# A change to a kernel

A Trainium2 kernel in Tile. Each change is traced through the code before it is run; then its result is given, and at the end why.

## The inputs

From the reference program:

~~~python
kernel_name = 'mk_macaron_d2_jaxref_r8_5292e3'
~~~

The reference program's inputs, by name, type and shape:

~~~text
L0_attn_x: float32 [2, 512, 512]
L0_attn_norm_w: float32 [512]
L0_attn_in_proj_w: float32 [18560, 512]
L0_attn_conv_w: float32 [10240, 4]
L0_attn_conv_b: float32 [10240]
L0_attn_dt_bias: float32 [128]
L0_attn_A_log: float32 [128]
L0_attn_Dp: float32 [128]
L0_attn_gnorm_w: float32 [8192]
L0_attn_out_proj_w: float32 [512, 8192]
L0_ffn_w1: int32 [5504, 64]
L0_ffn_s1: float32 [11008]
L0_ffn_w2: int32 [5504, 64]
L0_ffn_s2: float32 [11008]
L0_ffn_w3: int32 [5504, 64]
L0_ffn_s3: float32 [11008]
L1_attn_Wq: float32 [512, 512]
L1_attn_Wk: float32 [128, 512]
L1_attn_Wv: float32 [128, 512]
L1_attn_Wo: float32 [512, 512]
L1_ffn_Wq: float32 [64, 512]
L1_ffn_Wr: float32 [48, 64]
L1_ffn_aux_keys: float32 [128, 64]
L1_ffn_aux_values: float32 [128, 512]
L1_ffn_Wvd: float32 [32, 512]
L1_ffn_Wvu: float32 [512, 32]
L1_ffn_Wu1: float32 [128, 512]
L1_ffn_bu1: float32 [128]
L1_ffn_Wu2: float32 [1, 128]
L1_ffn_bu2: float32 [1]
L1_ffn_gate_w1: float32 []
L1_ffn_gate_bias: float32 []
L1_ffn_log_rel: float32 [128]
~~~

## The kernel

This version passes the check below. Parts that the changes do not touch are left out, as marked.

~~~python
from contextlib import ExitStack, contextmanager
import numpy as np
import concourse.bacc as bacc
import concourse.bass as bass
import concourse.tile as tile
from concourse import mybir
from concourse.bass_utils import run_bass_kernel_spmd as run_spmd
F32 = mybir.dt.float32
BF16 = mybir.dt.bfloat16
F32R = mybir.dt.float32r
I32 = mybir.dt.int32
AF = mybir.ActivationFunctionType
ALU = mybir.AluOpType
AX = mybir.AxisListType
P = 128
NB, S, D = 2, 512, 512
NT = NB * S // P
NC = S // P
KD = D // P
# ... lines 20 to 24 left out
    tiles = [(k[4 * i : 4 * i + 4], [(n, 0, P)]) for n, k in enumerate(kinds) for i in range(2)]
# ... lines 26 to 33 left out
NH, HP, NG = 128, 64, 8
# ... lines 35 to 40 left out
class Step:
    def __init__(self, g, b, q):
        self.g, self.b, self.q = g, b, q
        self.ct = g * PAIRS + q
        self.h0 = 2 * self.ct
        self.n = f"{self.ct}_{b}"
    def after(self):
        g, b = divmod(NB * self.g + self.b + 1, NB)
        return (g, b) if g < NG else None
class Memory:
    def __init__(self, k, n, pool, work):
        self.k, self.nc, self.n, self.pool, self.work = k, k.nc, n, pool, work
        self.hT, self.start, self.turn = k.norm_parts(f"m{n}", self.half, lazy=True)
        self.steps = k.norm_steps
        self.mv, self.rstd = k.norm_values
# ... lines 56 to 62 stand in the diff
    def half(self, t, h):
        x = self.k.x[t]
        self.nc.vector.scalar_tensor_tensor(
            out=x, in0=h, scalar=0.5, in1=x, op0=ALU.mult, op1=ALU.add
        )
        return h
    def spread(self):
        nc, n, lv = self.nc, self.n, self.u
# ... lines 71 to 79 stand in the diff
        )
        nc.vector.reciprocal(tot, tot)
        nc.vector.tensor_scalar(
            out=lv, in0=lv, scalar1=tot, scalar2=0.5, op0=ALU.mult, op1=ALU.mult
        )
    def learn(self, b):
        nc, n, m = self.nc, self.n, self.m
        pz = self.k.ps("dd", [P, S], f"pmz{n}_{b}")
        for k in range(KD):
            nc.tensor.matmul(
                pz, lhsT=m["m_wu1"][:, k, :], rhs=self.hT[b][:, k, :],
                start=k == 0, stop=k == KD - 1,
            )
        z, th = self.work("acc", f"mz{n}_{b}"), self.work("th", f"mt{n}_{b}")
        nc.scalar.activation(z, pz, AF.Identity, bias=m["m_cols"][:, 0:1])
        self.th[b] = z, th
    def gelu(self, b):
        nc, (z, th) = self.nc, self.th[b]
        nc.vector.tensor_tensor(out=th, in0=z, in1=z, op=ALU.mult)
        nc.vector.tensor_scalar(
            out=th, in0=th, scalar1=0.044715, scalar2=1.0, op0=ALU.mult, op1=ALU.add
        )
        nc.vector.tensor_tensor(out=th, in0=th, in1=z, op=ALU.mult)
        nc.scalar.activation(th, th, AF.Tanh, scale=float(np.sqrt(2.0 / np.pi)))
    def learned(self, b):
        nc, n, m = self.nc, self.n, self.m
        z, th = self.th.pop(b)
# ... lines 107 to 113 stand in the diff
                start=True, stop=True,
# ... lines 115 to 123 stand in the diff
                start=k == 0, stop=k == KD - 1,
            )
        q = self.q[b] = self.work("q", f"mq{n}_{b}")[:BOT]
# ... lines 127 to 133 stand in the diff
    def score(self, b, c):
        nc, n, m = self.nc, self.n, self.m
        t = b * NC + c
        cs = slice(c * P, (c + 1) * P)
        ps = self.k.ps("y", [P, 2, NSLOT], f"psc{n}_{t}")
        nc.tensor.matmul(ps[:, 0, :], lhsT=self.rq[b][:, cs], rhs=m["rk"], start=True, stop=True)
        nc.tensor.matmul(ps[:, 1, :], lhsT=self.q[b][:, cs], rhs=m["m_keys"], start=True, stop=True)
        sc, at, rest = (
            self.pool.tile([P, NSLOT], F32, tag=x, name=f"{x}{n}_{t}", bufs=1 + (x == "at"))
            for x in ("sc", "at", "rest")
        )
        for i, (dst, size) in enumerate(((sc, RDIM), (at, BOT))):
            nc.vector.scalar_tensor_tensor(
                out=dst, in0=ps[:, i, :], scalar=1.0 / float(np.sqrt(size)), in1=m["rel"],
                op0=ALU.mult, op1=ALU.add,
            )
        top = self.pool.tile([P, 8], F32, tag="top", name=f"top{n}_{t}", bufs=2)
        nc.vector.max(out=top, in_=sc)
        nc.vector.match_replace(out=rest, in_to_replace=top, in_values=sc, imm_value=-3e38)
        nc.vector.tensor_tensor(out=rest, in0=rest, in1=sc, op=ALU.is_equal)
        nc.vector.scalar_tensor_tensor(
            out=at, in0=rest, scalar=-BIG, in1=at, op0=ALU.mult, op1=ALU.add
        )
        nc.vector.tensor_reduce(out=top[:, 0:1], in_=at, axis=AX.X, op=ALU.max, negate=True)
        nc.scalar.activation(
            at, at, AF.Exp, bias=top[:, 0:1], accum_out=self.sums[:, t : t + 1]
        )
        self.at[t] = at
    def weight(self, b, c):
# ... lines 163 to 208 stand in the diff
        nc = self.nc
        self.const = ctx.enter_context(tc.tile_pool(name="const", bufs=1))
        self.xpool = ctx.enter_context(tc.tile_pool(name="xpool", bufs=1))
        self.dram = ctx.enter_context(
            tc.tile_pool(name="scratch", bufs=1, space=bass.MemoryType.DRAM)
        )
        masks = self.const.tile([P, 4, P], F32, name="masks")
        nc.sync.dma_start(out=masks, in_=a["masks"])
        self.ident = masks[:, 0, :]
        self.upper = masks[:, 1, :]
        self.below = masks[:, 2, :]
        self.ones = masks[:, 3, :]
        self.eps = self.const.tile([P, 2], F32, name="eps")
        nc.vector.memset(self.eps[:, 0:1], EPS)
        nc.vector.memset(self.eps[:, 1:2], 4.0 * EPS)
        self.npool = ctx.enter_context(tc.tile_pool(name="npool", bufs=1))
        self.x = [
            self.xpool.tile([P, D], F32, name=f"x{t}", tag=f"x{t}") for t in range(NT)
# ... lines 227 to 233 left out
    def ssm_const(self):
# ... lines 235 to 237 left out
        ):
            self.sc = pool
            self.small = pool.tile([P, 80 * 5 + 2 * NPT + KD], F32, name="small")
            self.later = pool.tile([P, S], F32, name="later")
            self.bias = pool.tile([P, 2, NH], F32, name="bias")
# ... lines 243 to 260 left out
    def ps(self, tag, shape, name):
        if tag not in self.psum:
            tag = "s"
        return self.psum[tag].tile(shape, F32, tag=tag, name=name)
# ... lines 265 to 268 left out
    def w2(self, src, name):
        t = self.w2pool.tile([P, D], F32, tag="w2", name=name)
        self.nc.sync.dma_start(out=t, in_=src)
        return t
    def norm_parts(self, tag, each=None, gain=None, lazy=False):
        nc, pool = self.nc, self.npool
        mv = pool.tile([P, NT, 2], F32, tag="mv", name=f"mv_{tag}", bufs=2)
        rstd = pool.tile([P, NT], F32, tag="rstd", name=f"rstd_{tag}", bufs=2)
        new = lambda b: self.xpool.tile([P, KD, S], F32, tag=f"hT{b}", name=f"hT{b}_{tag}")
        hT = [None if lazy else new(b) for b in range(NB)]
# ... lines 279 to 284 left out
        def root(t, to):
            nc.scalar.activation(
                rstd[:, t:to], mv[:, t:to, 1], AF.Sqrt, bias=self.eps[:, 0:1]
            )
        def centre(t):
            r = rstd[:, t : t + 1]
            h = pool.tile([P, D], F32, tag="h", name=f"h_{tag}{t}", bufs=3)
            nc.vector.tensor_scalar(
                out=h, in0=self.x[t], scalar1=mv[:, t, 0:1], scalar2=r,
                op0=ALU.subtract, op1=ALU.mult,
            )
            done[t] = h if each is None else each(t, h)
        def start(t):
# ... lines 298 to 300 left out
            nc.vector.reciprocal(r, r)
            centre(t)
        def over(t, to):
            nc.vector.reciprocal(rstd[:, t:to], rstd[:, t:to])
        self.norm_steps = stats, root, over, centre
        def turn(t, bank="tr"):
            h = done.pop(t)
            pt = self.ps(bank, [P, KD, P], f"hps_{tag}{t}")
            for k in range(KD):
                nc.tensor.transpose(pt[:, k, :], h[:, k * P : (k + 1) * P], self.ident)
            c = t % NC
            if hT[t // NC] is None:
                hT[t // NC] = new(t // NC)
            dst = hT[t // NC][:, :, c * P : (c + 1) * P]
            if gain is None:
                nc.scalar.copy(dst, pt)
            else:
                nc.vector.tensor_tensor(
                    out=dst, in0=pt, in1=gain.unsqueeze(2).to_broadcast([P, KD, P]), op=ALU.mult
# ... lines 320 to 335 left out
    def unpack_in(self, pool, which, ht):
# ... lines 337 to 340 left out
        sc = pool.tile([P, KD, P], F32, tag="sc", name=f"sc{which}_{ht}", bufs=3)
        for half in range(2):
            rows = slice(half * 64, half * 64 + 64)
            nc.sync.dma_start(out=wi[rows], in_=q)
            nc.sync.dma_start(out=sc[rows], in_=s[half].partition_broadcast(64))
# ... lines 346 to 349 left out
        nc.vector.tensor_tensor(out=wt, in0=wi, in1=sc, op=ALU.mult)
        return wt
    def unpack_out(self, pool, ht):
        nc = self.nc
        wi = pool.tile([P, D], I32, tag="wi", name=f"wi2_{ht}", bufs=3)
        sc = pool.tile([P, D], F32, tag="sc", name=f"sc2_{ht}", bufs=3)
        nc.sync.dma_start(out=wi, in_=self.a["q2"][ht])
        for qd in range(4):
            rows = slice(qd * 32, qd * 32 + 32)
            nc.sync.dma_start(
                out=sc[rows], in_=self.a["s2"][ht, qd].partition_broadcast(32)
# ... lines 361 to 367 left out
        wt = self.w2pool.tile([P, D], F32, tag="w2", name=f"w2_{ht}")
        nc.vector.tensor_tensor(out=wt, in0=wi, in1=sc, op=ALU.mult)
        return wt
    def ffn_norm(self, n):
        hT, _, turn = self.norm_parts(f"f{n}")
        return hT, self.norm_steps, turn
    def ffn(self, n, then=None, during=None):
# ... lines 375 to 379 left out
        def weight(which, ht):
            if first:
                t = (
                    self.unpack_out(pool, ht)
                    if which == 2
                    else self.unpack_in(pool, which, ht)
                )
                keep = self.dram.tile(
                    list(t.shape), F32, name=f"keep{which}_{ht}", tag=f"k{which}_{ht}"
                )
                keeps.append((keep, t))
                self.kept[which, ht] = keep
                return t
            load = self.w2 if which == 2 else self.w
            return load(self.kept[which, ht], f"wk{which}_{ht}")
# ... lines 395 to 400 left out
        def product(dst, w, x, start=True, stop=True):
            for k in range(2):
                nc.tensor.matmul(
                    dst, lhsT=w[:, k, :], rhs=x[:, k, :],
                    start=start and k == 0, stop=stop and k == 1, skip_group_check=True,
                )
        def sums(ht):
            w1, w3 = weight(1, ht), weight(3, ht)
            lo, hi = slice(0, 2), slice(2, 4)
            if ht:
# ... lines 411 to 414 left out
                tt(s[:, lo], w3[:, lo], w3[:, hi], ALU.add)
                tt(s[:, hi], s[:, lo], w1[:, lo], ALU.subtract)
                tt(u[:, hi], w1[:, lo], w3[:, lo], ALU.subtract)
                tt(u[:, lo], w1[:, hi], s[:, hi], ALU.subtract)
# ... lines 419 to 429 left out
        def gated(g, a):
            th = self.early.tile([P, S], F32, tag="th", name="th", bufs=2)
            nc.scalar.activation(th, a, AF.Tanh, scale=0.5)
            nc.vector.scalar_tensor_tensor(
                out=g, in0=th, scalar=1.0, in1=a, op0=ALU.add, op1=ALU.mult
            )
        def begin(ht):
            w1, w3, s, u = ws[ht]
            g = act[ht]
            x, r2, r7 = st[ht] = tuple(
                self.ps(tag, [P, S], f"f{tag}{n}_{ht}") for tag in ("mm", "dd", "y")
            )
            product(x, w1[:, :2], hT[0][:, :2], stop=False)
            nc.scalar.copy(g[:, 0, :], x)
            product(r2, w1[:, 2:], hT[0][:, 2:])
        def begun(ht):
            g = act[ht]
            tt(g[:, 0, :], st[ht][1], g[:, 0, :], ALU.add)
        def middle(ht):
# ... lines 449 to 451 left out
            product(x, s[:, 2:], T[1], start=False, stop=False)
            nc.scalar.copy(u2, x)
            product(r7, v[:, 2:], T[2], stop=False)
            product(x, s[:, :2], T[0], start=False, stop=False)
            nc.scalar.copy(u4, x)
            gated(act[ht][:, 0, :], act[ht][:, 0, :])
            tt(u4, r7, u4, ALU.add)
            st[ht] = x, r7, u2, u4
        def end(ht):
            w1, w3, s, u = ws.pop(ht)
            x, r7, u2, u4 = st.pop(ht)
            g = act[ht]
            product(x, u[:, :2], hT[1][:, 2:], start=False)
            product(r7, w3[:, 2:], T[3], start=False)
            gated(g[:, 1, :], x)
            tt(g[:, 1, :], g[:, 1, :], u4, ALU.mult)
            tt(u2, r7, u2, ALU.add)
            tt(g[:, 0, :], g[:, 0, :], u2, ALU.mult)
        with tc.tile_pool(name=f"ffn{n}", bufs=2) as pool, self.in_order():
            act = [
                pool.tile([P, NB, S], F32, tag=f"act{ht}", name=f"act{n}_{ht}", bufs=1)
# ... lines 473 to 478 left out
            U = [
                self.early.tile([P, 2, S], F32, tag=x, name=f"U{n}_{x}") for x in ("end", "whole")
# ... lines 481 to 496 left out
            sums(0)
            if first:
                self.load(1)
            p0 = banks(0, "mm" if first else "y", "dd" if first else "y")
            plain(0, 0, 0, *p0)
            if not first:
                plain(0, 0, 1, *p0)
                sums(1)
            for t in range(NC, NT):
# ... lines 506 to 511 left out
            over(NT - 1, NT)
            centre(NT - 1)
            if not first:
                begin(1)
            for t in range(NC + 1, NT):
# ... lines 517 to 521 left out
            p1 = banks(1, "mm", "dd")
            for i in range(2):
                plain(0, 1, i, *p1)
            tt(T[0], hT[1][:, :2], hT[0][:, :2], ALU.subtract)
            tt(T[1], hT[1][:, 2:], T[0], ALU.subtract)
            if first:
                sums(1)
            tt(T[2], hT[1][:, 2:], hT[1][:, :2], ALU.subtract)
            tt(T[3], hT[0][:, 2:], T[1], ALU.subtract)
# ... lines 531 to 533 left out
            w2.append(weight(2, 0))
            for ht in range(1, NHT):
# ... lines 536 to 538 left out
                if ht > 1:
                    end(ht - 1)
                keep()
                if ht + 1 < NHT:
                    sums(ht + 1)
                middle(ht)
                w2.append(weight(2, ht))
            keep()
            end(NHT - 1)
            parts = then() if then is not None else None
            if parts is not None:
                hT, start, turn = parts
            for t in range(NT):
                b, c = divmod(t, NC)
                po = self.ps("mm", [P, D], f"fo{n}_{t}")
                for ht in range(NHT):
                    nc.tensor.matmul(
                        po, lhsT=act[ht][:, b, c * P : (c + 1) * P], rhs=w2[ht],
                        start=ht == 0, stop=ht == NHT - 1,
                    )
                    if parts is not None:
                        during(t, ht, hT)
                if parts is not None and t > 0:
                    turn(t - 1)
                nc.vector.scalar_tensor_tensor(
                    out=self.x[t], in0=po, scalar=0.25, in1=self.x[t],
                    op0=ALU.mult, op1=ALU.add,
                )
                if parts is not None and t < NT - 1:
# ... lines 568 to 572 left out
    def ssm(self, hT, start, turn):
        tc, nc = self.tc, self.nc
        self.hT, self.start, self.turn = hT, start, turn
        with ExitStack() as ctx:
            self.sp = ctx.enter_context(tc.tile_pool(name="ssm", bufs=1))
            ctx.enter_context(self.banks("psum_s", tr=1, po=4, dd=1, mm=1, y=1))
            ctx.enter_context(self.in_order())
            self.steps = [
                Step(g, b, q) for g in range(NG) for b in range(NB) for q in range(PAIRS)
# ... lines 582 to 585 left out
    def ssm_norm(self):
# ... lines 587 to 589 left out
        nc.sync.dma_start(out=self.bias, in_=a["ssm_rows"].partition_broadcast(P))
# ... lines 591 to 596 left out
        ms = self.sc.tile([P, NT], F32, name="ms")
        def each(t, h):
            nc.gpsimd.tensor_tensor(out=self.x[t], in0=self.x[t], in1=h, op=ALU.add)
            sq = self.sc.tile([P, D], F32, tag="sqn", name=f"sqn{t}", bufs=2)
            m = ms[:, t : t + 1]
            nc.scalar.activation(sq, h, AF.Square, accum_out=m)
            nc.scalar.activation(m, m, AF.Sqrt, bias=self.eps[:, 0:1], scale=1.0 / D)
            nc.vector.reciprocal(m, m)
# ... lines 605 to 607 left out
    def dt_z(self, b):
        nc, (z, e, o) = self.nc, self.zeo
        bs = slice(b * NC, (b + 1) * NC)
# ... lines 611 to 617 left out
        nc.vector.tensor_tensor(
            out=z[:, bs, :], in0=pz, in1=self.bias[:, 0:1, :].to_broadcast([P, NC, NH]), op=ALU.add
        )
    def dt_exp(self, b):
        nc, (z, e, o) = self.nc, self.zeo
        bs = slice(b * NC, (b + 1) * NC)
        nc.scalar.activation(e[:, bs, :], z[:, bs, :], AF.Abs)
        nc.scalar.activation(e[:, bs, :], e[:, bs, :], AF.Exp, scale=-1.0)
    def dt_one(self, b):
        nc, (z, e, o) = self.nc, self.zeo
        bs = slice(b * NC, (b + 1) * NC)
        nc.vector.tensor_scalar(
            out=o[:, bs, :], in0=e[:, bs, :], scalar1=1.0, scalar2=None, op0=ALU.add
        )
    def dt_log(self, b):
        nc = self.nc
        bs = slice(b * NC, (b + 1) * NC)
        z, e, o = (v[:, bs, :] for v in self.zeo)
        nc.scalar.activation(self.dt[:, bs, :], o, AF.Ln)
        nc.vector.scalar_tensor_tensor(
            out=e, in0=o, scalar=-1.0, in1=e, op0=ALU.add, op1=ALU.subtract
        )
        nc.scalar.activation(o, self.dt[:, bs, :], AF.Exp, scale=-1.0)
    def dt_rest(self, b):
        nc = self.nc
        bs = slice(b * NC, (b + 1) * NC)
        z, e, o = (v[:, bs, :] for v in self.zeo)
        dt = self.dt[:, bs, :]
        nc.vector.tensor_tensor(out=e, in0=e, in1=o, op=ALU.mult)
        nc.vector.tensor_tensor(out=dt, in0=dt, in1=e, op=ALU.subtract)
    def a_dt(self, b):
        nc = self.nc
        bs = slice(b * NC, (b + 1) * NC)
        z, e, o = (v[:, bs, :] for v in self.zeo)
        dt = self.dt[:, bs, :]
        nc.vector.scalar_tensor_tensor(
            out=dt, in0=z, scalar=0.0, in1=dt, op0=ALU.max, op1=ALU.add
        )
        nc.vector.scalar_tensor_tensor(
            out=e, in0=dt, scalar=-1.0, in1=self.bias[:, 1:2, :].to_broadcast([P, NC, NH]),
            op0=ALU.mult, op1=ALU.mult,
        )
    def decay(self, b, name, tag):
        nc = self.nc
        bs = slice(b * NC, (b + 1) * NC)
        m = {"start": self.upper, "dt_end": self.below, "whole": self.ones}[name]
        pd = self.ps(tag, [P, NC, NH], f"pd_{name}{b}")
        nc.tensor.matmul(pd, lhsT=m, rhs=self.zeo[1][:, bs, :], start=True, stop=True)
        d = self.dec[name][:, bs, :]
        nc.scalar.activation(d, pd, AF.Exp)
        if name == "dt_end":
            nc.vector.tensor_tensor(out=d, in0=d, in1=self.dt[:, bs, :], op=ALU.mult)
    def row(self, b, i, tag):
# ... lines 671 to 673 left out
        pt = self.ps(tag, [P, NC, P], f"rt{i}_{b}")
        for c in range(NC):
            nc.tensor.transpose(pt[:, c, :], v[:, b * NC + c, :], self.ident)
        if b and i:
            to = self.early.tile([P, S], F32, tag="th", name=f"row{i}_{b}", bufs=2)
        else:
            to = to[:, b * NC : (b + 1) * NC, :].rearrange("p c t -> p (c t)")
        nc.vector.tensor_copy(to, pt.rearrange("p c t -> p (c t)"))
        nc.sync.dma_start(out=self.rows[b][:, i, :], in_=to)
    def ssm_setup(self, t, ht, hT):
        nc = self.nc
        if (t, ht) == (NC + 1, 1):
            self.hT = hT
            self.gw, self.sh, late = {}, {}, []
            self.rows = [
                self.dram.tile([NH, 2, S], F32, name=f"rows{b}", tag=f"rows{b}")
                for b in range(NB)
            ]
            z, e, o, self.dt, end, whole = (
                self.early.tile([P, NT, NH], F32, tag=x, name=x)
                for x in ("z", "e", "o", "dt", "end", "whole")
            )
            self.zeo = [z, e, o]
            self.dec = {"start": z, "dt_end": end, "whole": whole}
            self.wdt = self.w(self.a["w_in"][OT_DT], "wdt")
            nc.scalar.activation(self.bias[:, 1, :], self.bias[:, 1, :], AF.Exp)
# ... lines 700 to 702 left out
            self.group_b(0, 0, late, "dd")
            self.group_c(0, 0, late, "dd")
            for first, taps, end in late:
                first()
                taps()
                end()
# ... lines 709 to 712 left out
        elif (t, ht) == (NC + 3, 2):
            self.decay(0, "start", "y")
            self.row(0, 0, "tr")
        elif (t, ht) == (NC + 3, 4):
            self.decay(0, "whole", "y")
            self.decay(0, "dt_end", "dd")
        elif (t, ht) == (NC + 3, 6):
            self.row(0, 1, "tr")
    def setup_later(self, n, part):
        for at, f, *args in (
# ... lines 723 to 727 left out
            ((5, 2), self.decay, "start", "tr"),
            ((5, 3), self.row, 0, "tr"),
            ((6, 2), self.row, 1, "tr"),
            ((6, 3), self.decay, "dt_end", "tr"),
            ((7, 2), self.decay, "whole", "tr"),
        ):
            if at == (n, part):
                f(1, *args)
    def project(self, wt, b, name, tag="mm"):
# ... lines 737 to 742 left out
    def first_tap(self, p, ct, name):
        w = self.convw[:, ct, :]
        acc = self.early.tile([P, S], F32, tag="acc", name=f"acc_{name}", bufs=2)
        self.nc.scalar.activation(acc, p, AF.Identity, bias=w[:, 4:5], scale=w[:, 3:4])
        return p, w, acc, name
    def conv_taps(self, p, w, acc, name):
        for s in range(1, 4):
            self.nc.vector.scalar_tensor_tensor(
                out=acc[:, s:], in0=p[:, : S - s], scalar=w[:, 3 - s : 4 - s],
                in1=acc[:, s:], op0=ALU.mult, op1=ALU.add,
            )
        th = self.early.tile([P, S], F32, tag="th", name=f"th_{name}", bufs=2)
        self.nc.scalar.activation(th, acc, AF.Tanh)
        return th
    def silu(self, out, th, acc):
        self.nc.vector.scalar_tensor_tensor(
            out=out, in0=th, scalar=1.0, in1=acc, op0=ALU.add, op1=ALU.mult
# ... lines 760 to 764 left out
    def group_conv(self, g, b, late, tag, name, ot, ct, bufs):
# ... lines 766 to 771 left out
        def taps():
            sh["th" + name] = self.conv_taps(*c)
        def end():
            sh[name] = self.early.tile([P, S], F32, tag=name, name=n, bufs=bufs)
            self.silu(sh[name], sh["th" + name], c[2])
        late.append((first, taps, end))
    def group_b(self, g, b, late, tag="mm"):
        self.group_conv(g, b, late, tag, "BT", OT_B, NPT, 1)
    def group_c(self, g, b, late, tag="mm"):
        self.group_conv(g, b, late, tag, "CT", OT_C, NPT + NG, 2)
    def group_bt(self, g, b):
        nc, sh = self.nc, self.sh[g, b]
        pt = self.ps("tr", [P, NC, P], f"bt{g}_{b}")
        for c in range(NC - 1):
            nc.tensor.transpose(pt[:, c, :], sh["BT"][:, c * P : (c + 1) * P], self.ident)
        sh["Btok"] = self.sp.tile([P, NC - 1, P], F32, tag="Btok", name=f"Btok{g}_{b}", bufs=2)
        nc.scalar.copy(sh["Btok"], pt[:, : NC - 1, :])
    def group_cb(self, g, b, tag="tr"):
# ... lines 790 to 801 left out
    def within(self, cur):
# ... lines 803 to 807 left out
        for i in range(2):
            m = self.sp.tile([P, S], F32, tag="M", name=f"M{cur.n}_{i}", bufs=4)
            self.nc.vector.tensor_tensor_scan(
                out=m, data0=rows[:, i, 0, :], data1=self.later, initial=0.0,
                op0=ALU.add, op1=ALU.mult,
# ... lines 813 to 826 left out
    def gather(self, p2):
        if p2.q == 0:
            self.po = [self.ps("po", [P, D], f"po{p2.n}_{c}") for c in range(NC)]
        for c in range(NC):
            self.nc.tensor.matmul(
                self.po[c], lhsT=p2.yg[:, c * P : (c + 1) * P], rhs=self.wo[p2.ct],
                start=p2.q == 0, stop=p2.q == PAIRS - 1,
            )
    def period(self, n):
        nc, sp, a = self.nc, self.sp, self.a
        at = lambda i: self.steps[i] if 0 <= i < len(self.steps) else None
        cur, p1, p2 = at(n), at(n - 1), at(n - 2)
        late = []
        if p1 is not None:
# ... lines 841 to 843 left out
            nc.scalar.activation(v, p1.pg, AF.Tanh, scale=0.5)
            hc = sp.tile([P, NC, P], F32, tag="hc", name=f"hc{p1.n}", bufs=1)
            dt = self.dt[:, b * NC : b * NC + NC, h0 : h0 + 2]
            nc.vector.tensor_tensor(
                out=hc.rearrange(split, h=2), in0=p1.pt.rearrange(split, h=2),
# ... lines 849 to 851 left out
            for c in range(NC - 1):
                for i in range(2):
                    ch = slice(i * HP, (i + 1) * HP)
                    nc.scalar.mul(
                        hd[:, c, ch], p1.pt[:, c, ch],
# ... lines 857 to 859 left out
        if cur is not None:
# ... lines 861 to 864 left out
            p = self.project(self.gw[OT_HID + cur.ct], b, f"cp_h{cur.n}", "dd")
            after = cur.after()
            if after is not None and q == PAIRS - 3:
                self.group_b(*after, late)
            if after is not None and q == PAIRS - 2:
# ... lines 870 to 876 left out
            if n == 0:
                cur.pg = self.project(self.gw[cur.ct], b, f"pg{cur.n}")
                self.start(NT - 1)
            if n != 1:
                conv = self.first_tap(p, cur.ct, f"h{cur.n}")
            if n == 0 or late:
                th = self.conv_taps(*conv)
            if n == 0:
                self.group_bt(0, 0)
                self.turn(NT - 1, "po")
                self.group_cb(0, 0, "po")
# ... lines 888 to 893 left out
        if p1 is not None:
            pst = self.ps("tr", [P, NC, P], f"st{p1.n}")
# ... lines 896 to 902 left out
            for c in range(1, NC - 1):
                for i in range(2):
                    ch = slice(i * HP, (i + 1) * HP)
                    h = p1.h0 + i
                    nc.vector.scalar_tensor_tensor(
                        out=st[:, c, ch], in0=st[:, c - 1, ch],
                        scalar=self.dec["whole"][:, p1.b * NC + c, h : h + 1],
                        in1=pst[:, c, ch], op0=ALU.mult, op1=ALU.add,
# ... lines 911 to 913 left out
        for one in late:
            one[0]()
        if n == len(self.steps):
            centre(1)
        if p2 is not None:
            if n != len(self.steps):
                self.gather(p2)
            if p2.q == PAIRS - 1:
                pr = self.ps("tr", [P, NC], f"pr{p2.n}")
                for c in range(NC):
                    nc.tensor.matmul(
                        pr[:, c : c + 1], lhsT=p2.ssum[:, c * P : (c + 1) * P],
# ... lines 926 to 928 left out
                nc.scalar.activation(
                    r, pr, AF.Sqrt, bias=self.eps[:, 1:2], scale=1.0 / (PAIRS * P)
                )
                nc.vector.reciprocal(r, r)
        if cur is not None and after is not None:
# ... lines 934 to 937 left out
        if cur is not None:
            if n > 0:
                nc.scalar.activation(cur.M[1], cur.M[1], AF.Exp)
                self.setup_later(n, 1)
                if not late:
                    th = self.conv_taps(*conv)
            for one in late:
                one[1]()
# ... lines 946 to 948 left out
            self.silu(cur.hid, th, conv[2])
        if n == len(self.steps) + 1:
            for c in range(NC):
                x = self.x[p2.b * NC + c]
                nc.vector.scalar_tensor_tensor(
                    out=x, in0=self.po[c], scalar=r[:, c : c + 1], in1=x,
                    op0=ALU.mult, op1=ALU.add,
                )
        elif p2 is not None and p2.q == PAIRS - 1:
            for half in range(2):
                add = self.early.tile([P, 2, D], F32, tag="ez"[half], name=f"add{p2.n}_{half}", bufs=1)
                for i in range(2):
                    c = 2 * half + i
                    nc.scalar.mul(add[:, i, :], self.po[c], r[:, c : c + 1])
                    x = self.x[p2.b * NC + c]
                    nc.gpsimd.tensor_tensor(out=x, in0=x, in1=add[:, i, :], op=ALU.add)
        self.setup_later(n, 2)
        if p1 is not None:
# ... lines 967 to 987 left out
            nc.vector.scalar_tensor_tensor(
                out=p1.yg, in0=p1.hid, scalar=self.skip[:, p1.ct : p1.ct + 1], in1=py,
                op0=ALU.mult, op1=ALU.add,
# ... lines 991 to 995 left out
            else:
                sq = sp.tile([P, S], F32, tag="sq", name=f"sq{p1.n}", bufs=1)
                nc.scalar.activation(sq, p1.yg, AF.Square)
                nc.gpsimd.tensor_tensor(out=self.ssum, in0=self.ssum, in1=sq, op=ALU.add)
# ... lines 1000 to 1004 left out
        for one in late:
            one[2]()
        if n == len(self.steps):
            centre(2)
            turn(0)
            turn(1, "mm")
            centre(3)
        elif n == len(self.steps) + 1:
            self.normed[2](2, "dd")
            self.normed[2](3, "mm")
# ... lines 1015 to 1018 left out
        if cur is not None:
            if n:
                cur.pg = self.project(self.gw[cur.ct], b, f"pg{cur.n}")
            cur.pt = self.ps("tr", [P, NC, P], f"ht{cur.n}")
            for c in range(NC):
                nc.tensor.transpose(
                    cur.pt[:, c, :], cur.hid[:, c * P : (c + 1) * P], self.ident
# ... lines 1026 to 1028 left out
    def memory_setup(self, pool):
        with self.tc.tile_pool(name="mem_made", bufs=1) as made:
            self.memory_constants(pool, made)
    def memory_constants(self, pool, made):
        nc, a = self.nc, self.a
        m = self.m = {}
        for name, shape in (
            ("m_wq", [P, KD, BOT]), ("m_wr", [BOT, RDIM]), ("m_keys", [BOT, NSLOT]),
            ("m_vals", [P, KD, NSLOT]), ("m_wvd", [P, KD, VB]), ("m_wvu", [VB, D]),
            ("m_wu1", [P, KD, P]), ("m_cols", [P, 2]),
        ):
            at = made if name in ("m_vals", "m_wvd", "m_wvu") else pool
            m[name] = at.tile(shape, F32, name=name)
# ... lines 1042 to 1044 left out
        sc = m["sc"] = pool.tile([P, 3], F32, name="m_sc")
        nc.sync.dma_start(out=sc, in_=a["m_sc"].partition_broadcast(P))
        nc.vector.tensor_scalar(out=sc, in0=sc, scalar1=0.5, scalar2=None, op0=ALU.mult)
        p = self.ps("tr", [P, S], "p_rk")
# ... lines 1049 to 1053 left out
        p = self.ps("tr", [P, S], "p_vd")
        for k in range(KD):
            nc.tensor.matmul(
                p[:VB, :NSLOT], lhsT=m["m_wvd"][:, k, :], rhs=m["m_vals"][:, k, :],
                start=k == 0, stop=k == KD - 1,
            )
        vd = made.tile([VB, NSLOT], F32, name="m_vd")
        nc.scalar.copy(vd, p[:VB, :NSLOT])
        p = self.ps("tr", [P, D], "p_vu")
        nc.tensor.matmul(p, lhsT=vd, rhs=m["m_wvu"], start=True, stop=True)
        m["slots"] = pool.tile([P, D], F32, name="m_slots")
        nc.scalar.copy(m["slots"], p)
    def memory(self, then):
        with self.tc.tile_pool(name="mem0", bufs=1) as pool:
            m = Memory(
                self, 0, pool, lambda tag, name: pool.tile([P, S], F32, tag=tag, name=name, bufs=2)
            )
            for t in range(NT):
# ... lines 1072 to 1087 stand in the diff
                for t in range(NT):
                    m.add(t)
                    stats(t)
                    if t % NC == NC - 1:
                        root(t + 1 - NC, t + 1)
                    if t == NC:
                        over(0, NC)
                        for one in range(NC):
                            if one == NC - 1:
                                turn(0)
                            centre(one)
                        for one in range(1, NC):
                            turn(one)
                over(NC, NT)
                for t in range(NC, NT - 1):
                    centre(t)
                return hT, turn, centre
    def begin_last(self, pool):
        pairs = {}
        def work(tag, name):
            if tag == "wT":
                return pool.tile([P, S], F32, name=name)
            if self.tail is not None:
                return self.tail.tile([P, S], F32, name=name)
            if tag in ("acc", "q"):
                pair = self.ap.tile([P, 2, S], F32, tag="r2", name=name, bufs=2)
                pairs["th" if tag == "acc" else "rq"] = pair[:, 1, :]
                return pair[:, 0, :]
            return pairs.pop(tag)
        self.last, self.tail = Memory(self, 1, pool, work), None
    def end_last(self):
        m = self.last
        stats, root, over, centre = m.steps
        with self.in_order():
# ... lines 1122 to 1146 stand in the diff
        self.ws = {t: self.w(a["a_wqk"][t], f"a_wqk{t}") for t in (4, 0, 1, 2, 3)}
        self.rope = pool.tile([P, 4, S], F32, name="rope")
        nc.sync.dma_start(out=self.rope, in_=a["rope"])
        self.future = pool.tile([P, S], F32, name="future")
        nc.sync.dma_start(out=self.future, in_=a["a_future"])
        self.spread = pool.tile([P, 7, P], F32R, name="spread")
        self.pick = pool.tile([P, 8, P], F32R, name="pick")
        nc.gpsimd.dma_start(out=self.spread, in_=a["a_spread"])
        nc.gpsimd.dma_start(out=self.pick, in_=a["a_pick"])
        self.awo = [self.w2(a["a_wo"][k], f"a_wo{k}") for k in range(KD)]
        self.mask = pool.tile([P, 2, P], BF16, name="mask")
        nc.gpsimd.tensor_copy(self.mask[:, 0, :], self.ident)
        nc.gpsimd.tensor_scalar(
            out=self.mask[:, 1, :], in0=self.below, scalar1=-BIG, scalar2=None, op0=ALU.mult
        )
        self.V = [pool.tile([P, NC, AKV, 32], F32, name=f"V{b}") for b in range(NB)]
# ... lines 1163 to 1168 left out
    def attention(self, hT, *norm):
        self.hT = hT
        with self.tc.tile_pool(name="attn", bufs=1) as pool:
            self.ap = pool
            self.q2 = [pool.tile([P, NB, S], F32R, name=f"q2_{t}") for t in range(8)]
            self.k2 = [
                [pool.tile([P, NB, S], F32R, name=f"k2_{t}{i}") for i in range(2)]
# ... lines 1176 to 1180 left out
    def attend(self, turn, centre):
# ... lines 1182 to 1185 left out
        def measure(n=1):
            for one in ahead[:n]:
                self.maxima(0, 0, *one)
            del ahead[:n]
        for n in range(len(first) + 2):
            if n > 1:
                self.rotated(*first[n - 2])
            p = self.ps("pq", [P, S], f"pqk_{n}") if n < len(first) else None
            rot = self.ps("pq", [P, S], f"prot_{n}") if 0 < n <= len(first) else None
# ... lines 1195 to 1201 left out
            if n == 0:
                centre(NT - 1)
# ... lines 1204 to 1228 left out
        def at(n, f, *args):
            job(*divmod(n, NC), f, *args)
        for c in range(NC):
            at(37 + 2 * c, self.out_turn, 0, c, 0, KD)
            at(38 + 2 * c, self.out_product, 0, c, 0, KD, "s")
            at(38 + 2 * c, stats, c)
            at(46 + c, centre, c)
            at(47 + c, m.turn, c)
            at(56 + 2 * c - (c == 3), m.score, 0, c)
            at(57 + 2 * c - (c == 3), m.weight, 0, c)
        at(45, root, 0, NC)
        jobs[divmod(46, NC)].insert(0, (over, (0, NC)))
        for n, f in ((51, m.learn), (52, m.query), (53, m.gelu), (54, m.route), (55, m.learned)):
            at(n, f, 0)
# ... lines 1243 to 1246 left out
        tiles = [(b, t) for b in range(NB) for t in range(8)]
# ... lines 1248 to 1254 left out
        for n, (b, t, j) in enumerate(steps):
            to = tiles[n // NC + 1] if n // NC + 1 < len(tiles) else None
            for one in order[j]:
                if one == "weights":
                    self.weights_of(b, t, j)
                elif one == "weigh":
                    if n:
                        self.weigh(*steps[n - 1])
                elif one == "normalise":
                    if n:
                        self.normalise(*tiles[n // NC - 1])
                elif to:
                    self.maxima(*to, *one)
# ... lines 1268 to 1274 left out
        pt = self.ps("s", [P, NC, P], "pot_last")
        oT = self.ap.tile([P, NC, P], F32, tag="oT", name="oT_last", bufs=3)
        for c in range(NC):
            o = self.O[1][:, c].rearrange("p t d -> p (t d)")
            self.nc.tensor.transpose(pt[:, c, :], o[:, k * P :], self.ident)
        self.nc.scalar.copy(oT, pt)
        for c in range(NC):
            self.out_product(1, c, k, KD, "mx", {k: oT[:, c, :]})
    def parts(self, hi, lo, x):
        self.nc.scalar.copy(hi, x)
        self.nc.vector.tensor_tensor(out=lo, in0=x, in1=hi, op=ALU.subtract)
    def qk(self, b, u, half, p=None):
        nc, pool = self.nc, self.ap
        if half == 0:
            self.st[b, u] = {"p": self.ps("s", [P, S], f"pqk{u}_{b}") if p is None else p}
# ... lines 1290 to 1308 left out
    def rotate(self, b, u, p=None):
        nc = self.nc
        st = self.st[b, u]
        p = self.ps("s", [P, S], f"prot{u}_{b}") if p is None else p
        for i, x in enumerate(st["parts"]):
            nc.tensor.matmul(p, lhsT=self.spread[:, 0, :], rhs=x, start=i == 0, stop=i == 1)
# ... lines 1315 to 1317 left out
        nc.gpsimd.tensor_tensor(out=r[:, 0, :], in0=r[:, 0, :], in1=r[:, 1, :], op=ALU.add)
    def rotated(self, b, u):
# ... lines 1320 to 1327 left out
        nc.gpsimd.tensor_tensor(out=lo, in0=r[:, 0, :], in1=hi, op=ALU.subtract)
        st["rparts"] = hi, lo
    def spread_out(self, b, u, n, tag):
# ... lines 1331 to 1333 left out
        if u < 4:
            for i, x in enumerate(parts):
                nc.tensor.matmul(
                    pd, lhsT=self.spread[:, 1 + 2 * n + i, :], rhs=x, start=i == 0, stop=i == 1
# ... lines 1338 to 1341 left out
        nc.tensor.matmul(pd, lhsT=self.spread[:, 5 + half, :], rhs=parts[i], start=True, stop=True)
# ... lines 1343 to 1353 left out
    def maxima(self, b, t, first, *tiles):
        nc = self.nc
        ps = [self.ps("mx", [P, S], f"s{b}_{t}_{tiles[0]}_{first + y}") for y in range(2)]
        at, o = {}, 0
        for i in tiles:
            at[i] = slice(o, o + (i + 1) * P)
            o += (i + 1) * P
        for i in tiles:
            for y in range(2):
                rows = slice(32 * (first + y), 32 * (first + y) + 32)
                nc.tensor.matmul(
                    ps[y][:, at[i]], lhsT=self.q2[t][rows, b, i * P : (i + 1) * P],
# ... lines 1366 to 1368 left out
        for y in range(2):
            s = first + y
            for i in tiles:
                nk = (i + 1) * P
                junk = self.ap.tile([P, S], F32, tag="junk", name=f"j{b}_{t}_{i}_{s}", bufs=2)
                nc.vector.tensor_tensor_reduce(
                    out=junk[:, :nk], in0=ps[y][:, at[i]], in1=self.future[:, S - nk :],
                    scale=1.0, scalar=-3e38, op0=ALU.add, op1=ALU.max,
                    accum_out=self.tops[i][:, s, t : t + 1],
                )
    def turn_maxima(self, b, t):
        nc = self.nc
        pt = self.ps("s", [P, NC, P], f"pm{b}_{t}")
        for i, top in enumerate(self.tops):
            nc.tensor.transpose(pt[:, i, :], top.rearrange("p s r -> p (s r)"), self.ident)
        mT = self.mT[b, t] = self.ap.tile([P, S], F32R, tag="mT", name=f"mT{b}_{t}", bufs=2)
        nc.vector.tensor_scalar(
            out=mT, in0=pt.rearrange("p c t -> p (c t)"), scalar1=-1.0, scalar2=None, op0=ALU.mult
        )
    def weights_of(self, b, t, j):
# ... lines 1389 to 1391 left out
        ps = [self.ps("pq", [P, 2, S], f"w{b}_{t}_{j}_{x}") for x in range(2)]
# ... lines 1393 to 1413 left out
    def weigh(self, b, t, j):
# ... lines 1415 to 1417 left out
        w = self.wt.pop((b, t, j))
# ... lines 1419 to 1428 left out
    def normalise(self, b, t):
        nc = self.nc
        pt = self.ps("s", [P, NC, 4, 32], f"po{b}_{t}")
        for c in range(NC):
            nc.tensor.transpose(
                pt[:, c, :, :].rearrange("p s d -> p (s d)"), self.oraw[:, c * P : (c + 1) * P],
# ... lines 1435 to 1439 left out
        nc.vector.reciprocal(r, pt[:, :, :, HD])
        nc.vector.tensor_tensor(
            out=self.O[b][:, :, t, :].rearrange("p c (s d) -> p c s d", d=HD),
            in0=pt[:, :, :, :HD],
            in1=r.unsqueeze(3).to_broadcast([P, NC, 4, HD]), op=ALU.mult,
        )
    def out_turn(self, b, c, k0, k1):
        nc = self.nc
        o = self.O[b][:, c].rearrange("p t d -> p (t d)")
        pt = self.ps("s", [P, KD, P], f"pot{b}_{c}_{k0}")
        for k in range(k0, k1):
            nc.tensor.transpose(pt[:, k, :], o[:, k * P : (k + 1) * P], self.ident)
# ... lines 1452 to 1454 left out
        nc.scalar.copy(oT[:, k0:k1, :], pt[:, k0:k1, :])
    def out_product(self, b, c, k0, k1, tag, oT=None):
        nc = self.nc
        oT = oT or {k: self.oT[b, c][:, k, :] for k in range(k0, k1)}
        po = self.ps(tag, [P, D], f"pao{b}_{c}_{k0}")
        for k in range(k0, k1):
            nc.tensor.matmul(po, lhsT=oT[k], rhs=self.awo[k], start=k == k0, stop=k == k1 - 1)
        xt = self.x[b * NC + c]
        nc.vector.tensor_tensor(out=xt, in0=po, in1=xt, op=ALU.add)
    def store(self):
        for t in range(NT):
            self.nc.sync.dma_start(out=self.out[t * P : (t + 1) * P, :], in_=self.x[t])
def body(tc, a, out):
    with ExitStack() as ctx:
        k = Kernel(tc, ctx, a, out)
        four = {"tr": 2, "mm": 2, "dd": 2, "y": 2}
# ... lines 1471 to 1476 left out
        with k.banks("psum_e", dd=2, y=2, tr=2, mm=2):
# ... lines 1478 to 1481 left out
        with tc.tile_pool(name="mem1", bufs=1) as pool:
            k.begin_last(pool)
            with k.banks("psum_b", pq=2, mx=2, av=1, s=1):
# ... lines 1485 to 1530 left out
def layout(v):
    a = {"x": v["L0_attn_x"].reshape(NB * S, D), "masks": masks()}
# ... lines 1533 to 1540 left out
    w = by_hidden(np.concatenate([w, w], axis=1).reshape(D, HID).T)
    a["q2"] = w.reshape(NHT, P, D)
    s = np.repeat(v["L0_ffn_s2"], 2).reshape(D, HID // 32).T
    s = by_hidden(s, 32)
    a["s2"] = s.reshape(NHT, 4, D)
    a["w_in"] = w_tiles(v["L0_attn_in_proj_w"])
    a["w_out"] = v["L0_attn_out_proj_w"].T.reshape(NPT, P, D)
# ... lines 1548 to 1572 left out
    q = v["L1_attn_Wq"].reshape(AH, HD, D)[order].reshape(AH * HD, D)
# ... lines 1574 to 1579 left out
    a["a_wo"] = v["L1_attn_Wo"].T.reshape(AH, HD, D)[order].reshape(KD, P, D)
# ... lines 1581 to 1583 left out
def kernel(**inputs):
# ... lines 1585 to 1593 left out
    out = nc.dram_tensor("out_0_dram", (NB * S, D), F32, kind="ExternalOutput").ap()
# ... lines 1595 to 1597 left out
    return r.results[0]["out_0_dram"].reshape(NB, S, D)
~~~

## The check

Each version is built for the chip and then run in the instruction-level simulator with its race detector on. The run must end, and the outputs must be finite and agree with the reference within bounds. A version can fail by a data race, a semaphore race, a deadlock, NaN or inf, wrong values, a read of memory that it has not written, or a refusal by the build. The simulator fills memory that was never written with NaN and refuses most reads of bytes that still belong to an earlier tile. Tile gives a tile its slot at its first write; tiles of one tag take their slots in the order in which the code first writes them, while other ready work may be reordered; a deadlock over slots is found when the kernel is built.

## Change 1, to the kernel above

~~~diff
--- before.py
+++ after.py
@@ -56,7 +56,7 @@
         self.sums = pool.tile([P, NT], F32, name=f"wsum{n}")
         self.u = pool.tile([P, NT], F32, name=f"u{n}")
         self.g = pool.tile([P, NT], F32, name=f"gate{n}")
-        self.th, self.q, self.rq, self.at, self.wT = {}, {}, {}, {}, {}
+        self.th, self.q, self.rq, self.at, self.wT, self.po = {}, {}, {}, {}, {}, {}
     @property
     def m(self):
         return self.k.m
@@ -71,9 +71,11 @@
         nc.vector.tensor_tensor(out=lv, in0=self.mv[:, :, 1], in1=self.rstd, op=ALU.mult)
         nc.vector.tensor_tensor(out=lv, in0=lv, in1=self.rstd, op=ALU.mult)
         nc.scalar.activation(lv, lv, AF.Ln, bias=self.k.ones[:, 0:1])
+    def mean(self):
+        nc, n, lv = self.nc, self.n, self.u
         tot = self.pool.tile([P, 1], F32, name=f"tot{n}")
         nc.vector.tensor_reduce(out=tot, in_=lv, axis=AX.X, op=ALU.add)
-        pt = self.k.ps("y", [P, 1], f"ptot{n}")
+        pt = self.k.ps("dd", [P, 1], f"ptot{n}")
         nc.tensor.matmul(pt, lhsT=self.k.ones, rhs=tot, start=True, stop=True)
         nc.vector.tensor_scalar(
             out=tot, in0=pt, scalar1=1.0 / (NB * S), scalar2=1e-6, op0=ALU.mult, op1=ALU.add
@@ -107,7 +109,7 @@
         nc.vector.scalar_tensor_tensor(
             out=th, in0=th, scalar=1.0, in1=z, op0=ALU.add, op1=ALU.mult
         )
-        pl = self.k.ps("y", [P, NC], f"pl{n}_{b}")
+        pl = self.k.ps("dd", [P, NC], f"pl{n}_{b}")
         for c in range(NC):
             nc.tensor.matmul(
                 pl[:, c : c + 1], lhsT=th[:, c * P : (c + 1) * P], rhs=m["m_cols"][:, 1:2],
@@ -115,9 +117,9 @@
             )
         g = self.g[:, b * NC : (b + 1) * NC]
         nc.scalar.activation(g, pl, AF.Tanh, bias=m["sc"][:, 0:1], scale=0.25)
-    def query(self, b):
+    def query(self, b, tag="mm"):
         nc, n, m = self.nc, self.n, self.m
-        pq = self.k.ps("dd", [P, S], f"pmq{n}_{b}")
+        pq = self.k.ps(tag, [P, S], f"pmq{n}_{b}")
         for k in range(KD):
             nc.tensor.matmul(
                 pq[:BOT], lhsT=m["m_wq"][:, k, :], rhs=self.hT[b][:, k, :],
@@ -127,7 +129,7 @@
         nc.scalar.copy(q, pq[:BOT])
     def route(self, b):
         nc, n, m, q = self.nc, self.n, self.m, self.q[b]
-        pr = self.k.ps("dd", [P, S], f"pmr{n}_{b}")
+        pr = self.k.ps("tr", [P, S], f"pmr{n}_{b}")
         nc.tensor.matmul(pr[:RDIM], lhsT=m["m_wr"], rhs=q, start=True, stop=True)
         rq = self.rq[b] = self.work("rq", f"mrq{n}_{b}")[:RDIM]
         nc.scalar.copy(rq, pr[:RDIM])
@@ -163,46 +165,52 @@
         nc, n = self.nc, self.n
         if c == 0:
             self.wT[b] = self.work("wT", f"mw{n}_{b}")
-        pw = self.k.ps("dd", [P, P], f"pmw{n}_{b}_{c}")
+        pw = self.k.ps("tr", [P, P], f"pmw{n}_{b}_{c}")
         nc.tensor.transpose(pw, self.at.pop(b * NC + c), self.k.ident)
         nc.scalar.copy(self.wT[b][:, c * P : (c + 1) * P], pw)
-    def gate(self, b):
+    def gate(self, b, end=None):
         nc, m = self.nc, self.m
         bs = slice(b * NC, (b + 1) * NC)
         g, sums = self.g[:, bs], self.sums[:, bs]
-        nc.vector.tensor_scalar(
-            out=g, in0=g, scalar1=1.0, scalar2=1.25, op0=ALU.add, op1=ALU.mult
-        )
-        nc.vector.tensor_tensor(out=g, in0=g, in1=self.u[:, bs], op=ALU.add)
-        for one, two, op0, op1 in (
-            (0.0, 5.0, ALU.max, ALU.min),
-            (0.5, 1.0 / 1.5, ALU.subtract, ALU.mult),
-            (0.0, 1.0, ALU.max, ALU.min),
-        ):
-            nc.vector.tensor_scalar(out=g, in0=g, scalar1=one, scalar2=two, op0=op0, op1=op1)
-        nc.scalar.activation(g, g, AF.Tanh, bias=m["sc"][:, 2:3], scale=m["sc"][:, 1:2])
-        nc.vector.reciprocal(sums, sums)
-        nc.vector.tensor_scalar(
-            out=g, in0=g, scalar1=1.0, scalar2=0.5, op0=ALU.add, op1=ALU.mult
-        )
-        nc.vector.scalar_tensor_tensor(
-            out=g, in0=g, scalar=0.05, in1=g, op0=ALU.is_ge, op1=ALU.mult
-        )
-        nc.vector.scalar_tensor_tensor(
-            out=g, in0=g, scalar=0.5, in1=sums, op0=ALU.mult, op1=ALU.mult
-        )
-    def add(self, t):
-        nc = self.nc
+        if end is not True:
+            nc.vector.tensor_scalar(
+                out=g, in0=g, scalar1=1.0, scalar2=1.25, op0=ALU.add, op1=ALU.mult
+            )
+            nc.vector.tensor_tensor(out=g, in0=g, in1=self.u[:, bs], op=ALU.add)
+            for one, two, op0, op1 in (
+                (0.0, 5.0, ALU.max, ALU.min),
+                (0.5, 1.0 / 1.5, ALU.subtract, ALU.mult),
+                (0.0, 1.0, ALU.max, ALU.min),
+            ):
+                nc.vector.tensor_scalar(out=g, in0=g, scalar1=one, scalar2=two, op0=op0, op1=op1)
+            nc.scalar.activation(g, g, AF.Tanh, bias=m["sc"][:, 2:3], scale=m["sc"][:, 1:2])
+            nc.vector.tensor_scalar(
+                out=g, in0=g, scalar1=1.0, scalar2=0.5, op0=ALU.add, op1=ALU.mult
+            )
+            nc.vector.scalar_tensor_tensor(
+                out=g, in0=g, scalar=0.05, in1=g, op0=ALU.is_ge, op1=ALU.mult
+            )
+        if end is not False:
+            nc.vector.reciprocal(sums, sums)
+            nc.vector.scalar_tensor_tensor(
+                out=g, in0=g, scalar=0.5, in1=sums, op0=ALU.mult, op1=ALU.mult
+            )
+    def product(self, t, tag="mm"):
         b, c = divmod(t, NC)
-        po = self.k.ps("mm", [P, D], f"pmo{self.n}_{t}")
-        nc.tensor.matmul(
+        po = self.po[t] = self.k.ps(tag, [P, D], f"pmo{self.n}_{t}")
+        self.nc.tensor.matmul(
             po, lhsT=self.wT[b][:, c * P : (c + 1) * P], rhs=self.m["slots"],
             start=True, stop=True,
         )
+    def to_x(self, t):
         x = self.k.x[t]
-        nc.vector.scalar_tensor_tensor(
-            out=x, in0=po, scalar=self.g[:, t : t + 1], in1=x, op0=ALU.mult, op1=ALU.add
-        )
+        self.nc.vector.scalar_tensor_tensor(
+            out=x, in0=self.po.pop(t), scalar=self.g[:, t : t + 1], in1=x,
+            op0=ALU.mult, op1=ALU.add,
+        )
+    def add(self, t):
+        self.product(t)
+        self.to_x(t)
 class Kernel:
     def __init__(self, tc, ctx, a, out):
         self.tc, self.nc, self.a, self.out = tc, tc.nc, a, out
@@ -1072,16 +1080,29 @@
                 m.start(t)
                 m.turn(t)
             m.spread()
-            for b in range(NB):
-                m.learn(b)
-                m.gelu(b)
-                m.query(b)
-                m.route(b)
-                m.learned(b)
-                for c in range(NC):
-                    m.score(b, c)
-                    m.weight(b, c)
-                m.gate(b)
+            m.mean()
+            m.query(0)
+            m.route(0)
+            m.score(0, 0)
+            m.query(1)
+            m.learn(0)
+            m.score(0, 1)
+            m.weight(0, 0)
+            m.route(1)
+            m.learn(1)
+            m.gelu(0)
+            m.learned(0)
+            for c in range(2, NC):
+                m.score(0, c)
+                m.weight(0, c - 1)
+            m.weight(0, NC - 1)
+            m.gate(0)
+            m.gelu(1)
+            m.learned(1)
+            for c in range(NC):
+                m.score(1, c)
+                m.weight(1, c)
+            m.gate(1)
             with self.in_order():
                 hT, _, turn = then()
                 stats, root, over, centre = self.norm_steps
@@ -1122,25 +1143,40 @@
             for t in range(NC, NT):
                 stats(t)
             root(NC, NT)
+            for t in range(NC):
+                m.product(t, "y" if t < 2 else "mm")
             over(NC, NT)
             for t in range(NC, NT):
                 centre(t)
                 m.turn(t)
-        m.spread()
-        m.query(1)
-        m.route(1)
-        m.learn(1)
-        for c in range(NC):
-            m.score(1, c)
-            m.weight(1, c)
-        m.gelu(1)
-        m.learned(1)
-        m.gate(0)
-        for t in range(NC):
-            m.add(t)
-        m.gate(1)
-        for t in range(NC, NT):
-            m.add(t)
+                if t == NC + 1:
+                    m.spread()
+            m.mean()
+            m.query(1, "dd")
+            m.gate(0)
+            for t in range(NC):
+                m.to_x(t)
+            m.route(1)
+            m.score(1, 0)
+            m.score(1, 1)
+            m.learn(1)
+            m.weight(1, 0)
+            m.score(1, 2)
+            m.weight(1, 1)
+            m.gelu(1)
+            m.score(1, 3)
+            m.weight(1, 2)
+            m.learned(1)
+            m.product(NC)
+            m.gate(1, False)
+            m.product(NC + 1)
+            m.weight(1, 3)
+            m.gate(1, True)
+            for t in range(NC, NT):
+                if t > NC + 1:
+                    m.product(t, "y")
+            for t in range(NC, NT):
+                m.to_x(t)
     def attention_setup(self, pool):
         nc, a = self.nc, self.a
         self.wv = self.w(a["a_wv"], "a_wv")
~~~

### Trace

1. The diff in order.
   - `__init__`: adds a `self.po` dict to `Memory`.
   - `spread` is split. The tail becomes `mean`, with `tot` and `u`; `ptot` moves from PSUM tag "y" to "dd".
   - `learned`: `pl` moves from "y" to "dd".
   - `query`: `pq` takes a tag argument, default "mm", formerly "dd".
   - `route` and `weight`: "dd" becomes "tr".
   - `gate`: gains `end`, and the reciprocal of `sums` moves later.
   - `add`: split into `product` (PSUM, stored in `po[t]`) and `to_x` (x update).
   - `memory`: calls for b=0 and b=1 are interleaved.
   - `end_last`: products 0..3 come before the second half's turns, `spread` is called inside the loop, and everything stands under `in_order`.

2. `self.po` and names. `product` writes `self.po[t]` and `to_x` does `self.po.pop(t)`. The `Kernel` attribute `self.po` in `gather` belongs to another object. `mean`, `product` and `to_x` collide with none of the attributes printed (`th, q, rq, at, wT, po, sums, u, g, mv, rstd, steps, start, turn` among them). `mean` rebinds `lv` to `self.u` and unpacks `nc, n, lv`, so its body has all its names.

3. Is `u` complete before `mean` and `gate` read it? In `memory`, `m.spread()` is followed directly by `m.mean()`, and both come before `m.gate(0)`. In `end_last`, `spread` runs at t == NC+1 = 5. It reads `mv[:, :, 1]` and `rstd` for all eight tiles. `stats(4..7)`, `root(4, 8)` and `over(4, 8)` precede the centre loop, and `over(0, 4)` was queued at job 46 in `attend`. So `rstd` already holds reciprocals for tiles 6 and 7, whose `centre` comes later; `centre` only reads them. `m.mean()` follows the loop, then `gate(0)`. Every byte is written first.

4. Does splitting `gate` change the value? The old order was: scale and clamp, Tanh, reciprocal of `sums`, (g+1)*0.5, threshold, g*0.5*sums. The new one places the reciprocal after the threshold. The threshold does not read `sums`. With `end=None`, both `None is not True` and `None is not False` hold, so both blocks run. With `False` only the first runs, with `True` only the second. `gate(1, False)` and `gate(1, True)` together apply each operation once. The last operation reads `sums[:, 4:8]`; `score(1, 3)`, which writes column 7, precedes `gate(1, True)`. The first part needs `g[:, 4:8]`, written by `learned(1)` just before. `reciprocal` and the following read of `sums` are both on VectorE, where the Trainium skill (VectorE: DVE Perf Modes) warns that a same-engine read after write needs a semaphore. These are tile accesses, which Tile tracks as RAW and gives their waits.

5. `memory` tiles. The `work` tags have bufs=2.
   - "q": q0, q1. "rq": rq0, rq1. "acc": z0, z1. "th": th0, th1. "wT": w0, w1. Two tiles per tag in all, so no slot is reused.
   - `learn(1)` before `gelu(0)` keeps z0 and z1 alive together: two slots hold them.
   - The "at" tiles, bufs 2: score(0,0) is at0, score(0,1) is at1, weight(0,0) reads at0, score(0,2) is at2 in at0's slot, weight(0,1) reads at1, score(0,3) is at3, then weight(0,2) and weight(0,3). At most two are live, and each reader that frees a slot stands before the write that needs it.
   - For b=1, score and weight alternate, one live at a time.
   - "sc" and "rest" have one slot and are finished within one `score`.
   - `top`, bufs 2, ends with the Exp bias of the same score.

6. Dependencies in `memory`. score(0,0) needs `rq[0]` and `q[0]`, made by query(0) and route(0). weight(0,0) allocates `wT[0]` at c == 0; weights 1..3 follow. Scores for b=1 come after query(1) and route(1). learned(0) pops `th[0]` after gelu(0), and learned(1) pops `th[1]` after gelu(1). `learn(1)` reads `hT[1]`, made by the turns of t = 4..7 before; the next norm's hT tiles begin only under `then()`.

7. PSUM in `memory`. Every changed tag ("dd", "mm", "tr", "y") appears in `with k.banks("psum_e", dd=2, y=2, tr=2, mm=2)`; the call of `memory` under it is left out. Each PSUM tile made before the adds is evacuated within its own method, so none waits for a later call. `pl` takes four start=True columns of one bank; the later starts clear bits only, and no column accumulates, so the data stay.

8. The `attend` jobs. Under `psum_b` (pq, mx, av, s) all of "mm", "dd", "tr" and "y" are absent, and `ps` turns them into "s". `query(0)` with its default thus still lands in "s". Nothing moves there.

9. `end_last`: could held products starve a tag? The bank setting of this phase is left out; with two slots each, as `four` gives:
   - "y": po0, po1, then scores 0..3, then po6, po7.
   - "mm": po2, po3, then po4, po5.
   - "dd": ptot, pmq, pmz, pl.
   - "tr": turns 4..7, route, weights 0..3.
   
   po0..po3 are held until `to_x(0..3)`, which needs gate(0), which needs mean through "dd". In between come turns ("tr") and `query(1, "dd")`. None needs "y" or "mm", and `query` is explicitly sent away from the held "mm". The first score is after `to_x`. po4 and po5 fill "mm", po6 and po7 fill "y" after the fourth score is read. No cycle.

10. `end_last` operands. product(0..3) reads `wT[0]`, written by weight jobs 57, 59, 61 and 62 in `attend`; `work` puts "wT" in `pool`, not in a recycled "r2" pair. product(4) follows weight(1,0), product(5) follows weight(1,1), and products 6 and 7 follow weight(1,2) and weight(1,3). "at": at4, at5, weight(1,0) frees at4, at6, weight(1,1) frees at5, at7: two live. `q`, `rq`, z and th of b=1 each come from `self.tail.tile([P, S], F32, name=name)` under a name of their own, so the tail tiles share no slot.

11. x updates. `half` adds 0.5h to x[t] in `centre`, and `to_x(t)` adds g*po later: for t<4 `centre` ran in `attend`, for t≥4 in the loop. Each x[t] gets one `to_x`. `stats(4..7)` reads other x tiles than `to_x(0..3)` writes, and stands earlier anyway. The order of additions per tile is unchanged. Matmuls write PSUM and VectorE reads one PSUM operand per instruction, which the Trainium skill (PSUM — Partial Sum Buffer) permits.

12. Weighing. No missing writer, doubled update or slot cycle was found. The riskiest new access is the holding of po0..po3 in "y" and "mm" across the turns, mean and query(1); it closes with `m.query(1, "dd")` and with `m.to_x(t)` standing before `m.score(1, 0)`. What remains open is the unprinted bank setting around `end_last`. The forecast is a pass.

Verdict before the run: it passes the check (chance of passing: 88 in 100).

### Result

The version passed the check. It also gave the right result on a Trainium2 chip.

## Why change 1 passed

A near version deadlocked:

~~~text
DeadlockException: Deadlock detected!
Tile ptot1_18439 (needed by I-18440, InstMatmult from kernel.py::79) is waiting for a slot of tag 'y' of pool 'psum_c_y' (bufs=2); all of that tag's slots are held by pmo1_0_18388, pmo1_1_18390.
If the tiles on a line above must be live at the same time, raise bufs= for their tag or give some of them another tag.
  line 1631, in kernel: with tile.TileContext(nc) as tc:
~~~

From that version to this one:

~~~diff
--- before.py
+++ after.py
@@ -76,5 +76,5 @@
         tot = self.pool.tile([P, 1], F32, name=f"tot{n}")
         nc.vector.tensor_reduce(out=tot, in_=lv, axis=AX.X, op=ALU.add)
-        pt = self.k.ps("y", [P, 1], f"ptot{n}")
+        pt = self.k.ps("dd", [P, 1], f"ptot{n}")
         nc.tensor.matmul(pt, lhsT=self.k.ones, rhs=tot, start=True, stop=True)
         nc.vector.tensor_scalar(
~~~

The place easiest to break is `end_last`. There `m.product(t, "y" if t < 2 else "mm")` opens four PSUM tiles and stores them in `po`. They are read only by `m.to_x(t)`, after `m.gate(0)`. `gate` needs `u`, which `mean` rescales from `pt`. So `pt` must get a slot while the four tiles are held, and `self.k.ps("dd", [P, 1], f"ptot{n}")` gives it one: no held product has tag "dd".

The near version differs only in that line, with "y". Its message says `ptot1` waits for a slot of tag 'y' of pool 'psum_c_y' (bufs=2), held by `pmo1_0` and `pmo1_1`. Those slots free only at `to_x`, which waits on `mean`, which waits on `ptot1`: a cycle.

`m.query(1, "dd")` likewise keeps off "mm", where `pmo1_2` and `pmo1_3` sit; the failure with "mm" there is not run. The first later "y" users, the scores, come after the four `to_x` calls. The rule, that a slot frees only after its tile's last access, fits the message and the code.

The trace in hindsight. The forecast was right. Step 9 decided it: it puts `ptot` under "dd", po0 and po1 under "y", po2 and po3 under "mm", and shows that nothing between the products and `to_x` needs a held tag. Step 12 credits `m.query(1, "dd")` and the place of `to_x`, and leaves out the tag of `ptot`, the line whose absence deadlocked the near version; step 9 had it.

Step 9 rested on a left-out bank setting. The message confirms two slots for "y" in `end_last`; the pass shows that the other tags suffice there, without giving their counts.

To carry over. When a change issues PSUM products early and delays their reads, list every PSUM tile needed to produce the delayed reads' operands, and under `in_order` also every PSUM tile first written between the products and those reads, and check that each one's tag has a slot not held by those products.
